# A change to a kernel

A Trainium2 kernel in raw Bass. Each change is traced through the code before it is run; then its result is given, and at the end why.

## The inputs

From the reference program:

~~~python
kernel_name = 'mk_adj_ffn_d2_adj_256_032f1b'
~~~

The reference program's inputs, by name, type and shape:

~~~text
x: float32 [128, 64, 256]
adj: int32 [128, 64, 64]
L0_gnn_W: float32 [256, 256]
L0_gnn_a: float32 [512, 1]
L0_ffn_router_w: float32 [8, 256]
L0_ffn_w1: float32 [8, 256, 256]
L0_ffn_b1: float32 [8, 256]
L0_ffn_w2: float32 [8, 256, 256]
L0_ffn_b2: float32 [8, 256]
L1_gnn_W: float32 [256, 256]
L1_gnn_a: float32 [512, 1]
L1_ffn_Wg: float32 [256, 8]
L1_ffn_bg: float32 [8]
L1_ffn_bias: float32 [8]
L1_ffn_W1: float32 [8, 256, 512]
L1_ffn_b1: float32 [8, 512]
L1_ffn_W2: float32 [8, 512, 256]
L1_ffn_b2: float32 [8, 256]
~~~

## The kernel

This version passes the check below. Parts that the changes do not touch are left out, as marked.

~~~python
import concourse.bass as bass
from concourse import mybir
from contextlib import ExitStack
F32 = mybir.dt.float32
F16 = mybir.dt.float16
BF16 = mybir.dt.bfloat16
I16 = mybir.dt.int16
I32 = mybir.dt.int32
U32 = mybir.dt.uint32
U8 = mybir.dt.uint8
ALU = mybir.AluOpType
ACT = mybir.ActivationFunctionType
AX = mybir.AxisListType
P = 128
GRAPHS = 128
NODES = 64
D = 256
KC = D // P
TOKENS = GRAPHS * NODES
TILES = TOKENS // P
WA = D + 2
GT = 8
GROUPS = TILES // GT
E = 8
TOPK = 2
SLOT = 256
ST = SLOT // P
SU = 4
MIXED = E // 2
PHASES = (1, TOPK)
BIG = [TOKENS * TOPK // SLOT // n for n in PHASES]
RUN = [n + MIXED for n in BIG]
KEYS = [n + ST * MIXED for n in BIG]
SLOTS = [n * m for n, m in zip(PHASES, RUN)]
STILES = [n * ST for n in SLOTS]
TURN = (SU, 2 * SU)
TURNS = [(n - 2) // m for n, m in zip(BIG, TURN)]
SV = SU * ST
AHEAD_G = 12
ROW = 2 * D + TOPK
RING = 2 * SU
EARLY = 7
HID = (256, 512)
NEG_BIG = -9000000000000000.0
EPS = 1e-5
# ... lines 46 to 49 left out
BATCH = 16
# ... lines 51 to 53 left out
ROOT_GUESS = 0x5F3759DF
def at(n):
    return n + AHEAD
def build(nc, x_in, adj, W_gnn, a_gnn, router, gate_b, gate_bias, w1, b1, w2, b2, out):
    ctx = ExitStack()
    with ctx:
        def sb(name, shape, dt=F32):
            return ctx.enter_context(nc.sbuf_tensor(name, shape, dt))
        def sem(name):
            return ctx.enter_context(nc.semaphore(name))
# ... lines 64 to 71 stand in the diff
        out_rows = out.rearrange("b n d -> (b n) d")
        X = sb("X", [P, TILES * D])
        WREG = sb("WREG", [P, E * 8 * HID[1]], F16)
        ident = sb("ident", [P, P])
        ident16 = sb("ident16", [P, P], F16)
# ... lines 77 to 101 left out
        stats = sb("stats", [P, TILES * 6])
# ... lines 103 to 105 left out
        col = {n: cols[:, k * TILES:(k + 1) * TILES] for k, n in enumerate(names)}
        pos_both = sb("pos_both", [P, PAIRS], I32)
        pos_i = [pos_both[:, k * TILES:(k + 1) * TILES] for k in range(TOPK)]
        gates = cols[:, names.index("w1") * TILES:(names.index("w1") + TOPK) * TILES]
        gather_row = sb("gather_row", [P, max(STILES)], U32)
        scatter_row = sb("scatter_row", [P, max(STILES)], U32)
# ... lines 112 to 118 left out
        arena = sb("arena", [P, 9888])
        used = [0]
        def carve(n, start=None):
            if start is not None:
                used[0] = start
            a = arena[:, used[0]:used[0] + n]
            used[0] += n
            assert used[0] <= 9888
            return a
# ... lines 128 to 133 left out
        a_rows = carve(2 * 2 * D)
        junk = carve(D)
        stage_w = sb("stage_w", [P, 2048])
        adj_sb = [b2_bc[:, 512 * k:512 * (k + 1)].bitcast(I32) for k in range(2)]
# ... lines 138 to 144 stand in the diff
        lg, lg2, pf, onesd = (carve(512, 0 if k == 0 else None) for k in range(4))
        big_a, big_b = ([carve(512) for f in range(TOPK)] for k in range(2))
        eqm, sc, M1, M2 = (carve(256, 9 * 512 if k == 0 else None).bitcast(F16) for k in range(4))
        cmp_t = carve(max(n * m for n, m in zip(PHASES, KEYS)) * E)
        cmp_small = carve(TOPK * E * E)
        msum = carve(256).bitcast(F16)
        past = carve(TOPK * (max(KEYS) + E))
        tmp_i = [carve(PAIRS).bitcast(I32) for k in range(2)]
        assert used[0] <= tables_at
        lanes, blocks = carve(P, tables_at).bitcast(BF16), carve(max(STILES)).bitcast(BF16)
# ... lines 155 to 166 stand in the diff
        bank = [ctx.enter_context(nc.psum_tensor(f"bank{k}", [P, 512], F32)) for k in range(8)]
        go = sem("go")
        pool_tick = sem("pool_tick")
        const_pool = sem("const_pool")
        const_ready = sem("const_ready")
        gnn_in = sem2("gnn_in")
        small_in = sem("small_in")
        b2_in = sem("b2_in")
        setup_dve = sem("setup_dve")
        setup_mm = sem("setup_mm")
        x_loaded = [sem(f"x_loaded_{k}") for k in range(4)]
        adj_loaded = [sem(f"adj_loaded_{k}") for k in range(2)]
        x_stored, gates_stored = sem("x_stored"), sem("gates_stored")
        weights_loaded = [sem2(f"weights_loaded_{k}") for k in range(2)]
# ... lines 181 to 203 stand in the diff
                    if s is not None:
                        eng.sem_inc(s, AHEAD)
        def loop_wait(eng, s, value):
            eng.wait_ge(s, value)
            eng.wait_ge(go, 1)
        def yT_copied(eng, L, i, q):
            if q % 4 == 3:
                loop_wait(eng, yT_act[L], at(i * 2 + q // 4 + 1))
# ... lines 212 to 216 left out
            def mark(self, ins):
                ins.then_inc(self.s, 1)
                self.n += 1
                return self.n
            def wait(self, n=None):
                loop_wait(self.eng, self.s, self.base + (self.n if n is None else n))
# ... lines 223 to 230 left out
        def cut(a, start, n):
            return a[:, start:start + n] if isinstance(start, int) else a[:, bass.ds(start, n)]
# ... lines 233 to 239 left out
        def xs(t, n=1):
            return cut(X, t * D, n * D)
        def one(name, t, n=1):
            return cut(cols, names.index(name) * TILES + t, n)
# ... lines 244 to 265 left out
        def phase(s, L, more=0):
            return [(n // RUN[L], n % RUN[L]) for n in range(s, min(s + more, SLOTS[L]))]
        def all_slots(eng, L, table, per, ahead, slot, apart=()):
# ... lines 269 to 282 left out
        def rows_of():
            return token_rows.rearrange("(t p) c -> p t c", p=P)
# ... lines 285 to 298 left out
        def _(sp):
# ... lines 300 to 339 left out
            for L in range(2):
                F = HID[L]
# ... lines 342 to 367 left out
                sp.wait_ge(E_mm[L], at(GROUPS))
                sp.dma_start(b2_bc[:], b2[L].rearrange("(one e) d -> one (e d)", one=1).to_broadcast([P, E * D])).then_inc(b2_in, 16)
                with sp.Fori(0, TILES // 16) as i:
                    for h in range(4):
# ... lines 372 to 383 stand in the diff
                        fetch_weights(E // 2 + j // 2, j % 2)
# ... lines 385 to 391 stand in the diff
                j = s % RING
                sp.wait_ge(row_done[1], at(s + 1))
                for a in range(ST):
                    sp.dma_start(first_rows[(ST * s + a) * P:(ST * s + a + 1) * P, :],
                                 token_row(ST * j + a, 0, ROW)).then_inc(kept(s)[0], 16)
            for s in range(SLOTS[1] - RING, SLOTS[1]):
                sp.wait_ge(*written(s))
        @block.gpsimd
        def _(pool):
# ... lines 401 to 436 left out
            def inverse_root(g):
                v, r, u = (one(n, g * GT, GT) for n in ("var", "rstd", "ta"))
                pool.wait_ge(var_ready[0], at(g + 1))
                for k in range(3):
# ... lines 441 to 443 left out
                    ins = nc.gpsimd.tensor_tensor(r, r, u, ALU.mult)
# ... lines 445 to 448 left out
            for L in range(2):
                F = HID[L]
                def cut_weights(e, k):
# ... lines 452 to 457 left out
                    loop_wait(pool, scaled[L], at(e * 4 + 2 * k + 2))
                    nc.gpsimd.tensor_tensor(lo, stage, hi, ALU.subtract).then_inc(split_done[L], 1)
# ... lines 460 to 462 left out
                def diagonal(g):
                    pool.wait_ge(Wh_ev[L], at(GT * g + GT))
# ... lines 465 to 480 stand in the diff
                                       allow_small_or_imprecise_dtypes=True).then_inc(tables_ready[L], 1)
                def low_part(e, k):
                    stage, hi, lo = weight_parts(L, e, k)
                    pool.wait_ge(high_ready[L], at(e * 2 + k + 1))
                    nc.gpsimd.tensor_tensor(lo, stage, hi, ALU.subtract).then_inc(split_done[L], 1)
                if L == 0:
# ... lines 487 to 500 left out
                    cut_weights(GROUPS - 1, 0)
                    cut_weights(GROUPS - 1, 1)
                    pool.wait_ge(setup_dve, 2)
                    one_hot_rows()
# ... lines 505 to 512 stand in the diff
                            low_part((g - 3) // 2, (g - 3) % 2)
                    for g in range(GROUPS - 3, GROUPS):
# ... lines 515 to 517 left out
                with pool.Fori(0, TILES // 16) as i:
                    for q in range(8):
                        loop_wait(pool, hi_ready[L], at(i * 8 + q + 1))
                        nc.gpsimd.tensor_tensor(y16_4[:, 2 * q:2 * q + 2, D:2 * D], y32_4[:, 2 * (q % 4):2 * (q % 4) + 2, :],
                                                y16_4[:, 2 * q:2 * q + 2, 0:D], ALU.subtract).then_inc(yl_ready[L], 1)
# ... lines 523 to 534 stand in the diff
                    if s >= RING:
                        pool.wait_ge(*(kept if s - RING < RUN[1] else written)(s - RING))
                    for a in range(ST):
                        nc.gpsimd.indirect_dma_start(
                            out=token_row(ST * j + a, 0, ROW), out_offset=None, in_=first_rows if f else token_rows,
                            in_offset=bass.IndirectOffsetOnAxis(ap=gather_row[:, ST * s + a:ST * s + a + 1], axis=0)
                        ).then_inc(rows_in[j], 16)
                def fetch_early(s):
                    j = s - RUN[1]
                    for a in range(ST):
                        nc.gpsimd.indirect_dma_start(
                            out=token_row(ST * (RING + j) + a, 0, ROW), out_offset=None, in_=token_rows,
                            in_offset=bass.IndirectOffsetOnAxis(ap=early_row[:, ST * j + a:ST * j + a + 1], axis=0)
# ... lines 548 to 559 left out
                if L == 0:
                    for t in range(STILES[0]):
                        if t == 0:
                            for t_ in range(AHEAD_G):
                                gather(t_)
                        if t + AHEAD_G < STILES[0]:
# ... lines 566 to 572 stand in the diff
                    pool.wait_ge(slots_ready[1], at(2))
                    for s in range(R, R + EARLY):
                        fetch_early(s)
                    phase_written()
                    pool.wait_ge(slots_ready[1], at(3))
# ... lines 578 to 586 left out
        def _(pe):
# ... lines 588 to 596 left out
            def turn_x(L, n, q):
                if L == 0:
# ... lines 599 to 605 stand in the diff
                        last = nc.tensor.transpose(bank[q % 2][:, (2 * a + c) * P:(2 * a + c + 1) * P],
                                                   xs(n * GT + 2 * q + a)[:, c * P:(c + 1) * P], ident[:])
                last.then_inc(xT_mm[L], 1)
            def project(L, n, q):
                pe.wait_ge(xT_ev[L], at(4 * n + q + 1))
# ... lines 611 to 641 left out
            for L in range(2):
                F = HID[L]
# ... lines 644 to 742 left out
                for g in range(PAIRS // BATCH):
                    pe.wait_ge(hot_ready[L], at(g + 1))
                    f = g * BATCH // TILES if L else 0
                    nt = STILES[L] // PHASES[L]
# ... lines 747 to 753 left out
                def turn_over(s, u, i):
# ... lines 755 to 761 stand in the diff
                    else:
                        loop_wait(pe, rows_in[u % RING], i * (16 * ST) + 16 * ST * (u // RING + 1))
                        source = [token_row(ST * (u % RING) + a, 0, D).bitcast(F16) for a in range(ST)]
# ... lines 765 to 769 left out
                def hidden(s, u, e):
                    loop_wait(pe, T_ev[L], at(s + 1))
                    width = SLOT // len(e)
                    for fc in range(FC):
                        for a, ea in enumerate(e):
# ... lines 775 to 777 left out
                            for kc in range(KC):
                                for wh, yh in ((0, 0), (0, 1), (1, 0)):
                                    tb = ((u % 2) * 4 + yh * KC + kc) * SLOT + a * width
# ... lines 781 to 803 left out
                first = of_slots(pe, slot_block, L, phase(0, L, 2), 8 * F)
# ... lines 805 to 811 left out
        def _(act):
            credit(act, by_act)
            A = nc.scalar.activation
# ... lines 815 to 818 left out
            def scale_rows(L, n, j):
# ... lines 820 to 823 left out
                if L == 1 and t == 4:
                    act.wait_ge(rstd_ready[1], at(2))
                act.wait_ge(Wh_mm[L], at(t + 1))
                A(Wh[n % 2][:, j * WA:(j + 1) * WA], Wh_bank(t), ACT.Identity,
                  scale=one("rstd", t), bias=minus_one[:]).then_inc(Wh_ev[L], 1)
            def diagonal(L, n):
                act.wait_ge(Wh_ev[L], at(GT * n + GT))
                act.wait_ge(E_mm[L], at(n))
# ... lines 832 to 843 stand in the diff
            def copy_probs(L, g):
                act.wait_ge(PT_mm[L], at(g + 1))
                act.wait_ge(H_mm[L], at(4 * g))
                for r in range(2):
                    pr = slice(r * NODES, (r + 1) * NODES)
                    ins = A(probsT.rearrange("p (t c) -> p t c", t=GT)[pr, :, r * NODES:(r + 1) * NODES],
                            bank[5][pr, :].rearrange("p (t j) -> p t j", t=GT), ACT.Copy)
                ins.then_inc(PT_ev[L], 1)
            def exp_of_rows(L, g, q):
                act.wait_ge(H_mm[L], at(4 * g + q + 1))
                act.wait_ge(x_done[L], at(4 * g + q - 1))
                A(elu_e[q % 2], bank[6 + q % 2][:], ACT.Exp, bias=plus_one[:]).then_inc(elu_exp[L], 1)
            def high_part(L, e, k):
                stage, hi, _ = weight_parts(L, e, k)
                act.wait_ge(weights_loaded[k][L], e * 16 + 16)
                A(hi, stage, ACT.Copy, scale=WSCALE)
                A(stage, stage, ACT.Copy, scale=WSCALE).then_inc(high_ready[L], 1)
# ... lines 861 to 882 stand in the diff
                        copy_xT(L, n, 0)
# ... lines 884 to 902 left out
                    if n < GROUPS:
                        scale_rows(L, n, 6)
                        scale_rows(L, n, 7)
# ... lines 906 to 918 stand in the diff
                def normalise(i, q):
                    p = i * 4 + q
                    loop_wait(act, yl_ready[L], at(p - 3))
                    for a in range(2):
                        t = 2 * p + a
                        b = (2 * q + a) * D
                        ins = A(y32[:, b:b + D], xs(t), ACT.Identity, scale=one("rs2", t), bias=one("nm2", t))
                    ins.then_inc(y_ready[L], 1)
# ... lines 927 to 956 left out
                if L == 0:
                    with act.Fori(0, TILES // 8) as i:
                        for v in range(8):
                            t = i * 8 + v
                            ins = A(xs(t), xs(t), ACT.Identity, scale=one("rstd", t), bias=one("nm2", t))
                        ins.then_inc(x_plus_y[L], 1)
                def activate(s, u, e):
                    loop_wait(act, h_mm[L], at(s + 1))
                    loop_wait(act, h_split[L], at(s - 1))
                    base = L * E * HID[0] // P
                    width = SLOT // len(e)
                    for fc in range(FC):
                        for a, ea in enumerate(e):
                            h0, b0 = ((u % 2) * 4 + fc) * SLOT + a * width, (fc % 2) * SLOT + a * width
# ... lines 971 to 987 stand in the diff
            credit(dve, by_dve)
            V = nc.vector
            ch = Chain(dve, own)
            tt, stt, ts = V.tensor_tensor, V.scalar_tensor_tensor, V.tensor_scalar
            stats3 = stats[:].rearrange("p (t s) -> p t s", s=6)
            def st(k):
                return stats3[:, :, k:k + 1].rearrange("p t one -> p (t one)")
            def router_setup():
                dve.wait_ge(const_ready, 3)
                dve.wait_ge(setup_mm, 3)
                ch.mark(V.tensor_copy(rt_sb[:, 0:KC * E], bank[4][:, 0:KC * E]))
                ch.wait()
                ch.mark(ts(rt_sb[:], rt_sb[:], WSCALE, None, ALU.mult))
                ch.wait()
                rt3 = rt_sb[:].rearrange("p (c e) -> p c e", e=E)
                rt16_3 = rt16[:].rearrange("p (c e) -> p c e", e=2 * E)
                ch.mark(V.tensor_copy(rt16_3[:, :, 0:E], rt3))
                ch.wait()
                tt(rt16_3[:, :, E:2 * E], rt3, rt16_3[:, :, 0:E], ALU.subtract).then_inc(setup_dve, 1)
            def centre_weights(L):
                dve.wait_ge(setup_mm, L + 1)
                for c in range(KC):
                    ch.mark(stt(wg(L, c, 0, D), bank[4][:, 0:D], -1.0 / D, wg(L, c, 0, D), ALU.mult, ALU.add))
                ch.wait()
                for c in range(KC):
                    for j in range(2):
                        ch.mark(stt(junk, wg(L, c, 0, D), 1.0, a_rows[:, (2 * L + j) * D:(2 * L + j + 1) * D], ALU.mult, ALU.mult,
                                    accum_out=wg(L, c, D + j, 1)))
                        ch.wait()
                dve.sem_inc(setup_dve, 1)
            ch.mark(V.memset(probsT, 0.0))
            centre_weights(0)
            def mean_var(L):
# ... lines 1021 to 1027 left out
                stt(col["var"], col["tc"], 1.0 / D, col["td"], ALU.mult, ALU.add).then_inc(var_ready[L], 1)
            def rstd_of(L, n, r, m):
                dve.wait_ge(sd_ready[L], at(n))
                ch.mark(V.reciprocal(col[r], col["sd"]))
                ch.wait()
                ch.mark(stt(col[m], col["mean"], -1.0, col[r], ALU.mult, ALU.mult))
# ... lines 1034 to 1080 stand in the diff
                    ch.wait()
                    ch.mark(stt(u, u, -0.5, v, ALU.mult, ALU.mult))
                    ch.wait()
                    ins = stt(r_, u, 1.5, r_, ALU.add, ALU.mult)
                    if k < 2:
                        ch.mark(ins)
                ins.then_inc(rstd_ready[1], 1)
# ... lines 1088 to 1109 left out
            def add_relu(L, g, q):
                t = g * GT + 2 * q
                dve.wait_ge(elu_exp[L], at(4 * g + q + 1))
                stt(xs(t, 2), bank[6 + q % 2][:], -1.0, xs(t, 2), ALU.max, ALU.add).then_inc(relu_added[L], 1)
            def add_exp(L, g, q):
                t = g * GT + 2 * q
                dve.wait_ge(elu_exp[L], at(4 * g + q + 1))
                dve.wait_ge(relu_added[L], at(4 * g + q + 1))
                stt(xs(t, 2), elu_e[q % 2], 1.0, xs(t, 2), ALU.min, ALU.add).then_inc(x_done[L], 1)
            def second_stats(L, g):
                dve.wait_ge(x_done[L], at(4 * g + 4))
                for t in range(g * GT, (g + 1) * GT):
                    bn(t)
            for L in range(2):
                F = HID[L]
                FC = F // P
                if L == 1:
# ... lines 1127 to 1140 stand in the diff
                    if L == 1 and g + 1 < GROUPS:
                        first_rstd((g + 1) * GT, GT)
# ... lines 1143 to 1184 stand in the diff
                mean_var(L)
                rstd_of(L, 1, "rs2", "nm2")
                if L == 0:
                    ch.mark(ts(col["rstd"], col["rs2"], 1.0, None, ALU.add))
                    ch.wait()
                V.memset(ex[:], 0.0).then_inc(rs2_ready[L], 1)
# ... lines 1191 to 1332 left out
                def gate_values(w1, w2):
                    dve.wait_ge(e2_ready[L], at(1))
                    ch.mark(ts(col["tc"], col["ta"], 1.0, None, ALU.add))
                    ch.wait()
                    ch.mark(V.reciprocal(w1, col["tc"]))
                    ch.wait()
                    return tt(w2, col["ta"], w1, ALU.mult)
                by_gate = gates[:].rearrange("p (t k) -> p k t", k=TOPK)
                dve.wait_ge(tables_ready[L], at(2))
                for g in range(PAIRS // BATCH):
                    f = g * BATCH // TILES if L else 0
                    nt = STILES[L] // PHASES[L]
# ... lines 1345 to 1347 left out
                    now = slice(g * BATCH, (g + 1) * BATCH)
# ... lines 1349 to 1357 left out
                    if L == 0:
                        ch.wait(here)
                        tt(lanes_g, lanes_g, per_pair(row_code[:, now].bitcast(BF16), P), ALU.mult).then_inc(hot_ready[L], 1)
                    elif f == 0:
                        ch.wait()
                        tt(blocks_g, blocks_g, codes_g, ALU.mult).then_inc(hot_ready[L], 1)
                    else:
                        ch.wait()
                        places_g = hot(block_hot[g % 2], wide)[:, :, nt:2 * nt, :]
                        first_place = place_code[:, g * BATCH - TILES:(g + 1) * BATCH - TILES]
# ... lines 1368 to 1374 stand in the diff
                small_to = adj_e
                ct = [cmp_t[0:1, f * keys * E:(f + 1) * keys * E].rearrange("p (s e) -> p s e", e=E) for f in range(ph)]
                cs = [cmp_small[0:1, f * E * E:(f + 1) * E * E].rearrange("p (s e) -> p s e", e=E) for f in range(ph)]
                to_slot, to_small = past[0:1, 0:ph * keys], past[0:1, TOPK * max(KEYS):TOPK * max(KEYS) + ph * E]
# ... lines 1379 to 1391 left out
                for f in range(ph):
                    ch.mark(V.tensor_reduce(to_small[:, f * E:(f + 1) * E], cs[f], AX.X, ALU.add))
                ch.wait()
                for f in range(ph):
                    ch.mark(tt(late[f], late[f], to_small[:, f * E:(f + 1) * E], ALU.add))
# ... lines 1397 to 1410 stand in the diff
                    ts(scatter_row[:, nt:2 * nt].bitcast(I32), codes[:, nt:2 * nt], 16, FIRST_CODE + TOKENS, ALU.arith_shift_right,
                       ALU.bitwise_xor).then_inc(slots_ready[L], 1)
                def copy_T(s, u):
                    loop_wait(dve, T_mm[L], at(s + 1))
                    loop_wait(dve, h_mm[L], at(s - 1))
                    V.tensor_copy(tT[:, (u % 2) * 4 * SLOT:(u % 2 + 1) * 4 * SLOT], bank[u % 2][:].bitcast(F16)).then_inc(T_ev[L], 1)
# ... lines 1417 to 1423 left out
                def copy_out(s, u, i, e):
# ... lines 1425 to 1428 left out
                    for a, ea in enumerate(e):
                        o0 = u % SU * ST * D + a * width
                        ins = stt(o_sb[:, o0:o0 + width].rearrange("p (a d) -> p a d", d=D),
# ... lines 1432 to 1484 left out
~~~

## The check

Each version is built for the chip and then run in the instruction-level simulator with its race detector on. The run must end, and the outputs must be finite and agree with the reference within bounds. A version can fail by a data race, a semaphore race, a deadlock, NaN or inf, wrong values, a read of memory that it has not written, or a refusal by the build. The simulator fills memory that was never written with NaN and refuses most reads of bytes that still belong to an earlier tile.

## Change 1, to the kernel above

~~~diff
--- before.py
+++ after.py
@@ -64,8 +64,8 @@
         def sem2(name):
             return [ctx.enter_context(nc.semaphore(f"{name}_{L}")) if single_layer.get(name, L) == L else None for L in range(2)]
         single_layer = {"pool_diag": 0, "pool_rstd": 0, "mask_ready": 0, "scaled": 0, "act_diag": 1, "rstd_ready": 1, "high_ready": 1, "x_plus_y": 0,
-                        "combined": 0, "gates_ready": 1, "row_done": 1, "low_mm": 1, "low_done": 1, "squares_done": 1, "mean_ready": 1}
-        table = nc.dram_tensor("split_tokens", (TOKENS, 2 * D), F16, kind="Internal").ap()
+                        "weighted": 0, "row_done": 1, "low_mm": 1, "low_done": 1}
+        table = nc.dram_tensor("split_tokens", (TOKENS, D + TOPK), F32, kind="Internal").ap()
         yslots = nc.dram_tensor("expert_outputs", (STILES[0] * P, D), F32, kind="Internal").ap()
         token_rows = nc.dram_tensor("token_rows", (TOKENS, ROW), F32, kind="Internal").ap()
         first_rows = nc.dram_tensor("first_rows", (RUN[1] * SLOT, ROW), F32, kind="Internal").ap()
@@ -138,7 +138,7 @@
         diag = b2_bc[:, 1024:1536]
         s1_up = b2_bc[:, 1536:1536 + GT]
         squared = [b2_bc[:, k * D:(k + 1) * D] for k in range(4)]
-        ring0 = WREG[:, 4 * 8 * HID[1]:].bitcast(F32)
+        chosen_by = [stats[:, k * STILES[0]:(k + 1) * STILES[0]] for k in range(TOPK)]
         y32 = carve(8 * D, 0)
         y16 = carve(16 * D).bitcast(F16)
         yT = carve(2 * 2 * D).bitcast(F16)
@@ -155,12 +155,16 @@
         lane_hot = [carve(P * BATCH // 2, 0 if h == 0 else None).bitcast(BF16) for h in range(2)]
         block_hot = [carve(max(STILES) * BATCH // 2).bitcast(BF16) for h in range(2)]
         assert used[0] <= 9 * 512
-        gat = carve(SV * D, 0).bitcast(F16)
+        gat = carve(SV * (D + TOPK), 0)
         tT = carve(2 * 2 * SLOT).bitcast(F16)
         hid = carve(2 * 4 * SLOT)
         hid_hi = carve(4 * SLOT).bitcast(F16)
         hid_lo = carve(4 * SLOT).bitcast(F16)
         o_sb = carve(SV * D)
+        picked = carve(SV)
+        part = carve(SV)
+        def gathered_row(u, start, n):
+            return gat[:, u * (D + TOPK) + start:u * (D + TOPK) + start + n]
         def token_row(k, start, n):
             return X[:, k * ROW + start:k * ROW + start + n]
         assert (RING + EARLY) * ST * ROW <= TILES * D
@@ -181,23 +185,25 @@
         y_stored = [sem2(f"y_stored_{k}") for k in range(4)]
         gathered = [sem(f"gathered_{k}") for k in range(SU)]
         stored = [sem(f"stored_{k}") for k in range(SU)]
-        y_gathered = [sem(f"y_gathered_{k}") for k in range(4)]
+        first_added = [sem(f"first_added_{k}") for k in range(2)]
+        both_added = [sem(f"both_added_{k}") for k in range(2)]
         rows_in = [sem(f"rows_in_{k}") for k in range(RING)]
-        early_in, early_from = y_gathered[0:(EARLY + 3) // 4], 16 * TOPK * TILES // 4
+        early_in, early_from = first_added, 16 * TILES // 2
         scattered = [sem(f"scattered_{k}") for k in range(RING)]
         row_stored = [(stored[k], 16 + 16 * (SLOTS[0] // SU)) for k in range(SU)] + [(x_loaded[k], 16 * (TILES // 16)) for k in range(RING - SU)]
         own = sem("dve_own")
+        picks_made = sem("picks_made")
         tables_ready, mask_ready, pool_diag, pool_rstd, scaled, split_done, yl_ready = by_pool = [sem2(n) for n in (
             "tables_ready", "mask_ready", "pool_diag", "pool_rstd", "scaled", "split_done", "yl_ready")]
         xT_mm, Wh_mm, E_mm, PT_mm, H_mm, yT_mm, logit_mm, rank_mm, inv_mm, T_mm, h_mm, o_mm, low_mm = by_pe = [sem2(n) for n in (
             "xT_mm", "Wh_mm", "E_mm", "PT_mm", "H_mm", "yT_mm", "logit_mm", "rank_mm", "inv_mm", "T_mm", "h_mm", "o_mm", "low_mm")]
-        (act_diag, exp_done, PT_ev, Wh_ev, elu_exp, xT_ev, y_ready, sd_ready, high_ready, e2_ready, h_act, x_plus_y, yT_act, low_done, squares_done) = by_act = [sem2(n) for n in (
+        (act_diag, exp_done, PT_ev, Wh_ev, elu_exp, xT_ev, y_ready, sd_ready, high_ready, e2_ready, h_act, x_plus_y, yT_act, low_done, weighted) = by_act = [sem2(n) for n in (
             "act_diag", "exp_done", "PT_ev", "Wh_ev", "elu_exp", "xT_ev", "y_ready", "sd_ready",
-            "high_ready", "e2_ready", "h_act", "x_plus_y", "yT_act", "low_done", "squares_done")]
-        (combined, var_ready, rstd_ready, sm_ready, norm_ready, relu_added, x_done, rs2_ready, hi_ready, yT_ev, gap_ready,
-         msum_ready, gates_ready, hot_ready, slots_ready, T_ev, h_high, h_split, o_ev, row_done, mean_ready) = by_dve = [sem2(n) for n in (
-            "combined", "var_ready", "rstd_ready", "sm_ready", "norm_ready", "relu_added", "x_done", "rs2_ready", "hi_ready",
-            "yT_ev", "gap_ready", "msum_ready", "gates_ready", "hot_ready", "slots_ready", "T_ev", "h_high", "h_split", "o_ev", "row_done", "mean_ready")]
+            "high_ready", "e2_ready", "h_act", "x_plus_y", "yT_act", "low_done", "weighted")]
+        (var_ready, rstd_ready, sm_ready, norm_ready, relu_added, x_done, rs2_ready, hi_ready, yT_ev, gap_ready,
+         msum_ready, gates_ready, hot_ready, slots_ready, T_ev, h_high, h_split, o_ev, row_done) = by_dve = [sem2(n) for n in (
+            "var_ready", "rstd_ready", "sm_ready", "norm_ready", "relu_added", "x_done", "rs2_ready", "hi_ready",
+            "yT_ev", "gap_ready", "msum_ready", "gates_ready", "hot_ready", "slots_ready", "T_ev", "h_high", "h_split", "o_ev", "row_done")]
         def credit(eng, sems):
             for pair in sems:
                 for s in pair:
@@ -372,12 +378,9 @@
                         sp.wait_ge(yl_ready[L], at(i * 8 + 2 * h + 2))
                         y4 = y16[:, 4 * h * 512:(4 * h + 4) * 512]
                         now = bass.ds(i * 16 + 4 * h, 4)
-                        if L == 0:
-                            sp.dma_start(table.rearrange("(t p) c -> p t c", p=P)[:, now, :],
-                                         y4.rearrange("p (t c) -> p t c", t=4)).then_inc(y_stored[h][L], 16)
-                        else:
-                            sp.dma_start(rows_of()[:, now, 0:D],
-                                         y4.bitcast(F32).rearrange("p (t c) -> p t c", t=4)).then_inc(y_stored[h][L], 16)
+                        rows_here = rows_of() if L else table.rearrange("(t p) c -> p t c", p=P)
+                        sp.dma_start(rows_here[:, now, 0:D],
+                                     y4.bitcast(F32).rearrange("p (t c) -> p t c", t=4)).then_inc(y_stored[h][L], 16)
                 if L == 1:
                     for j in range(2, E):
                         sp.wait_ge(low_mm[1], at(2 * (j - 2) + 2))
@@ -385,7 +388,7 @@
                 if L == 0:
                     for s in range(SLOTS[0]):
                         u = s % SU
-                        sp.wait_ge(o_ev[L], at(s + 1))
+                        sp.wait_ge(weighted[0], at(s + 1))
                         sp.dma_start(yslots[s * SLOT:(s + 1) * SLOT, :].rearrange("(a p) d -> p a d", p=P),
                                      o_sb[:, u * ST * D:(u + 1) * ST * D].rearrange("p (a d) -> p a d", a=ST)).then_inc(stored[u], 16)
             for s in range(RUN[1]):
@@ -465,16 +468,19 @@
                     pool.wait_ge(E_mm[L], at(g))
                     nc.gpsimd.tensor_tensor(diag.rearrange("p (t j) -> p t j", t=GT), rows(stacked_id[:], GT),
                                             bc(s_of(g, 1), NODES), ALU.mult).then_inc(pool_diag[L], 1)
-                def gather_outputs(g):
-                    for t in range(g * GT, (g + 1) * GT):
-                        if t >= 2 * GT and t % 2 == 0:
-                            pool.wait_ge(xT_mm[1], at((t - 2 * GT) // 2 + 1))
-                        for k in range(TOPK):
-                            o = (TOPK * (t % (2 * GT)) + k) * D
-                            nc.gpsimd.indirect_dma_start(
-                                out=ring0[:, o:o + D], out_offset=None, in_=yslots,
-                                in_offset=bass.IndirectOffsetOnAxis(ap=pos_i[k][:, t:t + 1].bitcast(U32), axis=0)
-                            ).then_inc(y_gathered[t // 4 % 4], 16)
+                def add_choice(k, h):
+                    landed = (first_added, both_added)[k][h % 2]
+                    if h >= 2:
+                        pool.wait_ge(landed, 64 * (h // 2))
+                    if k:
+                        pool.wait_ge(first_added[h % 2], 64 * (h // 2 + 1))
+                    elif h >= 4:
+                        pool.wait_ge(xT_mm[1], at(2 * (h - 3)))
+                    for t in range(4 * h, 4 * h + 4):
+                        nc.gpsimd.indirect_dma_start(
+                            out=xs(t), out_offset=None, in_=yslots,
+                            in_offset=bass.IndirectOffsetOnAxis(ap=pos_i[k][:, t:t + 1].bitcast(U32), axis=0),
+                            compute_op=ALU.add).then_inc(landed, 16)
                 def one_hot_rows():
                     for t_, n in ((lanes, P), (blocks, max(STILES))):
                         nc.gpsimd.iota(t_.rearrange("p (l t) -> p l t", t=2), pattern=[[1, n], [0, 2]], base=0, channel_multiplier=0,
@@ -505,8 +511,13 @@
                 else:
                     for u in range(SU):
                         pool.wait_ge(stored[u], 16 + 16 * (SLOTS[0] // SU))
+                    pool.wait_ge(x_plus_y[0], at(TILES // 8))
+                    add_choice(0, 0)
                     for g in range(GROUPS):
-                        gather_outputs(g)
+                        for h in range(2 * g, 2 * g + 2):
+                            if h + 1 < 2 * GROUPS:
+                                add_choice(0, h + 1)
+                            add_choice(1, h)
                         if g == 1:
                             one_hot_rows()
                         if g >= 3:
@@ -523,12 +534,14 @@
                 for h in range(4):
                     pool.wait_ge(y_stored[h][L], 16 + 16 * (TILES // 16))
                 pool.wait_ge(slots_ready[L], at(1))
+                pool.wait_ge(gates_stored, 16 + 16 * L)
                 def gather(t):
                     u = t % SV
                     if u % ST == 0 and t >= SV:
                         pool.wait_ge(T_mm[0], at(t // ST - SU + 1))
+                        pool.wait_ge(picks_made, 2 * ST * (t // ST - SU + 1))
                     nc.gpsimd.indirect_dma_start(
-                        out=gat[:, u * 512:(u + 1) * 512], out_offset=None, in_=table,
+                        out=gathered_row(u, 0, D + TOPK), out_offset=None, in_=table,
                         in_offset=bass.IndirectOffsetOnAxis(ap=gather_row[:, t:t + 1], axis=0)).then_inc(gathered[u // ST], 16)
                 def fetch(s):
                     f, j = s // RUN[1], s % RING
@@ -566,7 +579,6 @@
                             gather(t + AHEAD_G)
                 else:
                     pool.wait_ge(x_stored, 16 * GROUPS)
-                    pool.wait_ge(gates_stored, 16)
                     R = RUN[1]
                     for s in range(R):
                         fetch(s)
@@ -599,7 +611,7 @@
                     c = 2 * n + q // 2
                     pe.wait_ge(x_loaded[c % 4], 16 * (c // 4) + 16)
                 else:
-                    pe.wait_ge(combined[0], at(GT * n + 2 * q + 2))
+                    pe.wait_ge(both_added[q // 2], 64 * (n + 1))
                 pe.wait_ge(xT_ev[L], at(4 * n + q - 1))
                 for a in range(2):
                     for c in range(KC):
@@ -755,7 +767,7 @@
                     v = u % TURN[L]
                     if L == 0:
                         loop_wait(pe, gathered[u % SU], i * (16 * ST) + 16 * ST * (u // SU + 1))
-                        source = [gat[:, (u % SU * ST + a) * 512:(u % SU * ST + a + 1) * 512] for a in range(ST)]
+                        source = [gathered_row(u % SU * ST + a, 0, D).bitcast(F16) for a in range(ST)]
                     elif isinstance(s, int) and RUN[1] <= s < RUN[1] + EARLY:
                         pe.wait_ge(early_in[(s - RUN[1]) // 4], early_from + 16 * ST * min(4, EARLY - (s - RUN[1]) // 4 * 4))
                         source = [token_row(ST * (RING + s - RUN[1]) + a, 0, D).bitcast(F16) for a in range(ST)]
@@ -832,12 +844,6 @@
                 for j in range(GT):
                     A(diag[:, j * NODES:(j + 1) * NODES], stacked_id[:], ACT.Identity, scale=s_of(n, 1)[:, j:j + 1])
                 A(s1_up, s_of(n, 0), ACT.Identity, bias=plus_two[:]).then_inc(act_diag[L], 1)
-            def squares(g, h):
-                act.wait_ge(mean_ready[1], at(2 * g + h + 1))
-                act.wait_ge(squares_done[1], at(2 * g + h))
-                for t in range(g * GT + 4 * h, g * GT + 4 * h + 4):
-                    ins = A(squared[t % 4], xs(t), ACT.Square, bias=one("tb", t), accum_out=one("var", t))
-                ins.then_inc(squares_done[1], 1)
             def exponent(L, g):
                 act.wait_ge(sm_ready[L], at(g + 1))
                 A(scores, scores, ACT.Exp).then_inc(exp_done[L], 1)
@@ -861,22 +867,17 @@
             for L in range(2):
                 F = HID[L]
                 FC = F // P
-                if L == 1:
-                    squares(0, 0)
                 copy_xT(L, 0, 0)
                 copy_xT(L, 0, 1)
                 if L == 1:
                     for j in range(4):
                         scale_rows(L, 0, j)
-                    squares(0, 1)
                 copy_xT(L, 0, 2)
                 copy_xT(L, 0, 3)
                 for j in range(4 * L, GT):
                     scale_rows(L, 0, j)
                 if L == 1:
                     diagonal(L, 0)
-                    squares(1, 0)
-                    squares(1, 1)
                 for g in range(GROUPS):
                     n = g + 1
                     if n < GROUPS:
@@ -906,13 +907,8 @@
                     exp_of_rows(L, g, 1)
                     if n < GROUPS and L == 1:
                         diagonal(L, n)
-                    ahead = L == 1 and g + 2 < GROUPS
                     exp_of_rows(L, g, 2)
-                    if ahead:
-                        squares(g + 2, 0)
                     exp_of_rows(L, g, 3)
-                    if ahead:
-                        squares(g + 2, 1)
                 act.wait_ge(var_ready[L], at(1 if L else GROUPS + 1))
                 A(col["sd"], col["var"], ACT.Sqrt, bias=eps_col[:]).then_inc(sd_ready[L], 1)
                 act.wait_ge(rs2_ready[L], at(1))
@@ -971,17 +967,43 @@
                             ins = A(hid[:, h0:h0 + width], bank[2 + 2 * (u % 2) + fc // 2][:, b0:b0 + width],
                                     ACT.Gelu if L == 0 else ACT.Relu, bias=cut(b1T, ea * FC + (base + fc), 1), scale=1.0 / WSCALE)
                     ins.then_inc(h_act[L], 1)
+                def pick_gates(s, u, i):
+                    def choice(k, a):
+                        return cut(chosen_by[k], ST * s + a, 1)
+                    loop_wait(act, gathered[u % SU], i * (16 * ST) + 16 * ST * (u // SU + 1))
+                    for a in range(ST):
+                        r = u % SU * ST + a
+                        A(part[:, r:r + 1], gathered_row(r, D, 1), ACT.Identity, scale=choice(0, a)).then_inc(picks_made, 1)
+                    for a in range(ST):
+                        r = u % SU * ST + a
+                        loop_wait(act, picks_made, s * (2 * ST) + a + 1)
+                        A(picked[:, r:r + 1], gathered_row(r, D + 1, 1), ACT.Identity, scale=choice(1, a),
+                          bias=part[:, r:r + 1]).then_inc(picks_made, 1)
+                def weigh(s, u):
+                    loop_wait(act, o_ev[0], at(s + 1))
+                    loop_wait(act, picks_made, s * (2 * ST) + 2 * ST)
+                    for a in range(ST):
+                        r = u % SU * ST + a
+                        ins = A(o_sb[:, r * D:(r + 1) * D], o_sb[:, r * D:(r + 1) * D], ACT.Identity, scale=picked[:, r:r + 1])
+                    ins.then_inc(weighted[0], 1)
                 def slot(s, u, i, es):
+                    if L == 0:
+                        weigh(s, u)
                     if u + 2 < SLOTS[L]:
                         activate(s + 2, u + 2, es[2])
-                if L == 1:
-                    act.wait_ge(gates_ready[1], at(1))
-                    with nc.allow_non_contiguous_dma(reason="two gates at the end of each token's row"):
-                        act.dma_start(rows_of()[:, :, 2 * D:ROW], gates[:].rearrange("p (t k) -> p t k", k=TOPK)).then_inc(gates_stored, 16)
-                act.wait_ge(slots_ready[L], at(1))
+                    if L == 0 and u + 3 < SLOTS[L]:
+                        pick_gates(s + 3, u + 3, i)
+                act.wait_ge(gates_ready[L], at(1))
+                rows_here, last_column = (rows_of(), 2 * D) if L else (table.rearrange("(t p) c -> p t c", p=P), D)
+                with nc.allow_non_contiguous_dma(reason="two gates at the end of each token's row"):
+                    act.dma_start(rows_here[:, :, last_column:last_column + TOPK], gates[:].rearrange("p (t k) -> p t k", k=TOPK)).then_inc(gates_stored, 16)
+                act.wait_ge(slots_ready[L], at(1 if L else 2))
                 first = of_slots(act, slot_expert, L, phase(0, L, 2), 1)
                 for s in range(2):
                     activate(s, s, first[s])
+                if L == 0:
+                    for s in range(3):
+                        pick_gates(s, s, 0)
                 all_slots(act, L, slot_expert, 1, 2, slot)
         @block.vector
         def _(dve):
@@ -1034,47 +1056,34 @@
                 ch.wait()
             def bn(t):
                 ch.mark(V.bn_stats(stats[:, t * 6:(t + 1) * 6], xs(t)))
-            def add_outputs(g, h):
-                t0 = g * GT + 4 * h
-                dve.wait_ge(x_plus_y[0], at(TILES // 8))
-                dve.wait_ge(y_gathered[t0 // 4 % 4], 128 * (g // 2 + 1))
-                for k in range(TOPK):
-                    for t in range(t0, t0 + 4):
-                        o = (TOPK * (t % (2 * GT)) + k) * D
-                        ins = stt(xs(t), ring0[:, o:o + D], one(f"w{k + 1}", t), xs(t), ALU.mult, ALU.add,
-                                  **(dict(accum_out=one("mean", t)) if k else {}))
-                        if k:
-                            ins.then_inc(combined[0], 1)
-                    if k == 0:
-                        ch.mark(ins)
-                        ch.wait()
-                dve.wait_ge(combined[0], at(t0 + 4))
-                ts(one("tb", t0, 4), one("mean", t0, 4), -1.0 / D, None, ALU.mult).then_inc(mean_ready[1], 1)
             def first_stats(L, g, h):
+                if L == 1:
+                    dve.wait_ge(both_added[h], 64 * (g + 1))
                 for t in range(g * GT + 4 * h, g * GT + 4 * h + 4):
                     c = t // 4
-                    dve.wait_ge(x_loaded[c % 4], 16 * (c // 4) + 16)
+                    if L == 0:
+                        dve.wait_ge(x_loaded[c % 4], 16 * (c // 4) + 16)
                     bn(t)
-            def first_norm(L, g):
-                ch.wait()
-                b, c, d = (one(n, g * GT, GT) for n in ("tb", "tc", "td"))
-                ch.mark(tt(b, cut(st(1), g * GT, GT), cut(st(4), g * GT, GT), ALU.subtract))
-                ch.mark(tt(c, cut(st(2), g * GT, GT), cut(st(5), g * GT, GT), ALU.add))
+            def first_norm(L, first, n):
+                ch.wait()
+                b, c, d = (one(name, first, n) for name in ("tb", "tc", "td"))
+                ch.mark(tt(b, cut(st(1), first, n), cut(st(4), first, n), ALU.subtract))
+                ch.mark(tt(c, cut(st(2), first, n), cut(st(5), first, n), ALU.add))
                 ch.wait()
                 ch.mark(stt(d, b, 0.25, b, ALU.mult, ALU.mult))
                 ch.wait()
-                v, r = (one(n, g * GT, GT) for n in ("var", "rstd"))
+                v, r = (one(name, first, n) for name in ("var", "rstd"))
                 ch.mark(ts(c, c, 1.0 / D, EPS, ALU.mult, ALU.add))
                 ch.wait()
                 ch.mark(tt(v, c, d, ALU.add))
                 ch.wait()
-                ts(r.bitcast(I32), v.bitcast(I32), -0.5, float(ROOT_GUESS), ALU.mult, ALU.add).then_inc(var_ready[0], 1)
+                guess = ts(r.bitcast(I32), v.bitcast(I32), -0.5, float(ROOT_GUESS), ALU.mult, ALU.add)
+                if L == 0:
+                    guess.then_inc(var_ready[0], 1)
+                else:
+                    ch.mark(guess)
             def first_rstd(first, n):
                 v, r_, u = (one(c, first, n) for c in ("var", "rstd", "ta"))
-                dve.wait_ge(squares_done[1], at((first + n) // 4))
-                ch.mark(ts(v, v, 1.0 / D, EPS, ALU.mult, ALU.add))
-                ch.wait()
-                ch.mark(ts(r_.bitcast(I32), v.bitcast(I32), -0.5, float(ROOT_GUESS), ALU.mult, ALU.add))
                 for k in range(3):
                     ch.wait()
                     ch.mark(tt(u, r_, r_, ALU.mult))
@@ -1127,14 +1136,12 @@
                     ch.mark(V.memset(probsT, 0.0))
                 for g in range(2):
                     for h in range(2):
-                        if L == 1:
-                            add_outputs(g, h)
-                            if g == 0:
-                                first_rstd(4 * h, 4)
-                        else:
-                            first_stats(L, g, h)
-                    if L == 0:
-                        first_norm(L, g)
+                        first_stats(L, g, h)
+                        if L == 1 and g == 0:
+                            first_norm(L, 4 * h, 4)
+                            first_rstd(4 * h, 4)
+                    if L == 0 or g:
+                        first_norm(L, g * GT, GT)
                 for g in range(GROUPS):
                     ahead = g + 2 < GROUPS
                     soft(L, g)
@@ -1143,42 +1150,27 @@
                     if g:
                         add_relu(L, g - 1, 3)
                     if g:
-                        add_exp(L, g - 1, 2 + (L == 0))
+                        add_exp(L, g - 1, 3)
                     normalise_probs(L, g)
-                    if g and L == 1:
-                        add_exp(L, g - 1, 3)
                     if g:
                         second_stats(L, g - 1)
-                    if L == 0:
-                        if ahead:
-                            first_stats(L, g + 2, 0)
-                        add_relu(L, g, 0)
-                        add_exp(L, g, 0)
-                        if ahead:
-                            first_stats(L, g + 2, 1)
-                        add_relu(L, g, 1)
-                        add_exp(L, g, 1)
-                        if ahead:
-                            first_norm(L, g + 2)
-                        if g == 3:
-                            centre_weights(1)
-                        if g == 5:
-                            router_setup()
-                        add_relu(L, g, 2)
-                        add_exp(L, g, 2)
-                    else:
-                        if ahead:
-                            add_outputs(g + 2, 0)
-                        add_relu(L, g, 0)
-                        if ahead:
-                            add_outputs(g + 2, 1)
-                        add_relu(L, g, 1)
-                        add_exp(L, g, 0)
-                        add_relu(L, g, 2)
-                        add_exp(L, g, 1)
+                    if ahead:
+                        first_stats(L, g + 2, 0)
+                    add_relu(L, g, 0)
+                    add_exp(L, g, 0)
+                    if ahead:
+                        first_stats(L, g + 2, 1)
+                    add_relu(L, g, 1)
+                    add_exp(L, g, 1)
+                    if ahead:
+                        first_norm(L, (g + 2) * GT, GT)
+                    if L == 0 and g == 3:
+                        centre_weights(1)
+                    if L == 0 and g == 5:
+                        router_setup()
+                    add_relu(L, g, 2)
+                    add_exp(L, g, 2)
                 add_relu(L, GROUPS - 1, 3)
-                if L == 1:
-                    add_exp(L, GROUPS - 1, 2)
                 add_exp(L, GROUPS - 1, 3)
                 second_stats(L, GROUPS - 1)
                 ch.wait()
@@ -1368,7 +1360,7 @@
                         ch.mark(tt(places_g, blocks_g, per_pair(first_place.bitcast(BF16), nt), ALU.mult))
                         ch.wait()
                         tt(blocks_g, blocks_g, codes_g, ALU.mult).then_inc(hot_ready[L], 1)
-                    if L == 1 and g == 1:
+                    if g == 1:
                         gate_values(by_gate[:, 0, :], by_gate[:, 1, :]).then_inc(gates_ready[L], 1)
                 row0 = lambda a, n: a[0:1, :].rearrange("p (one e) -> p one e", one=1).to_broadcast([1, n, E])
                 key = lambda n: slot_key[L][0:1, 0:n].rearrange("p (s one) -> p s one", one=1).to_broadcast([1, n, E])
@@ -1397,14 +1389,19 @@
                 ch.wait()
                 ch.mark(ts(slot_expert[:, 0:ph * keys], to_slot, float(E - 1), None, ALU.min))
                 ch.mark(ts(slot_block[:, 0:ph * keys], to_slot, float(E - 1), float(8 * F), ALU.min, ALU.mult))
-                if L == 0:
-                    ch.mark(gate_values(col["w1"], col["w2"]))
                 ch.wait()
                 dve.wait_ge(inv_mm[L], at(PAIRS // BATCH))
                 nt = ST * RUN[L]
                 codes = bank[2][:, 0:nt * (2 * ph - 1)].bitcast(I32)
                 ts(gather_row[:, 0:nt].bitcast(I32), codes[:, 0:nt], 16, TOKENS - 1, ALU.arith_shift_right, ALU.bitwise_and).then_inc(slots_ready[L], 1)
-                if L == 1:
+                if L == 0:
+                    second = scatter_row[:, 0:nt].bitcast(I32)
+                    ch.mark(ts(second, codes, 30, 1, ALU.arith_shift_right, ALU.bitwise_and))
+                    ch.wait()
+                    ch.mark(V.tensor_copy(chosen_by[1], second))
+                    ch.wait()
+                    ts(chosen_by[0], chosen_by[1], -1.0, 1.0, ALU.mult, ALU.add).then_inc(slots_ready[0], 1)
+                else:
                     ts(early_row.bitcast(I32), codes[:, nt:nt + ST * EARLY], 16, TOKENS - 1, ALU.arith_shift_right,
                        ALU.bitwise_and).then_inc(slots_ready[L], 1)
                     ts(gather_row[:, nt:2 * nt].bitcast(I32), codes[:, 2 * nt:3 * nt], 16, PLACE_CODE - 1, ALU.arith_shift_right, ALU.bitwise_and)
~~~

### Trace

1. Hunks in order.
 - Semaphore table: `weighted` added, `combined`, `squares_done` and `mean_ready` dropped, `gates_ready` now on both layers; `table` becomes (8192, 258) F32.
 - `ring0` goes; `chosen_by` views `stats`.
 - `gat` grows to 8*258 words; `picked` and `part` are new.
 - `y_gathered` becomes `first_added` and `both_added`; the expression for `early_from` changes; `picks_made` is new.
 - sp: table store through an F32 view; yslots store waits `weighted`.
 - pool: `add_choice` accumulates by DMA into X; `gather` also waits `picks_made`; `gates_stored` wait moves.
 - pe: `both_added` wait, new source view.
 - act: squares go; `pick_gates`, `weigh` and a gates DMA come.
 - dve: bn statistics for both layers, reordered group loop, early gates, `chosen_by` computed.

2. Space. `gat` 2064, `tT` 1024, `hid` 2048, `hid_hi` 1024, `hid_lo` 1024, `o_sb` 2048 give 9232 words; `picked` and `part` end at 9248, below 9888. `chosen_by` takes 2*136 = 272 of 384 words of `stats`. The 16 extra words of `gat` enter `block_hot`, which PE reads for inv_mm. Gathers wait `slots_ready` at(1), and DVE sets that after `dve.wait_ge(inv_mm[L], at(PAIRS // BATCH))`. That overlap is ordered.

3. Table contents. sp writes columns 0:256 as F32 views of 512 halves, ACT writes 256:258 from `gates`. Does a gather see both? Pool waits all four `y_stored` and `gates_stored` 16 for L=0, 32 for L=1. Each layer issues one such DMA, so the counts match. `gathered_row(...,0,D).bitcast(F16)` is 512 halves, as PE had before. The DMA sits on the ACT queue with no cast, and 8192 short runs spread over 16 engines stay far under the 65,535 that the Trainium skill gives in "DMA: Bandwidth & Descriptors".

4. Gate values. `gate_values(by_gate[:, 0, :], by_gate[:, 1, :])` writes (t k) order, and the DMA reads `p (t k) -> p t k`. The w1 write is chained before `tt(w2...)`, which increments `gates_ready`. The users of `col["w1"]` (`add_outputs`) are gone.

5. Which choice. Does bit 30 mark the second choice? FIRST_CODE is in left-out lines. L=1 XORs the second-choice code with FIRST_CODE + TOKENS to reach the token row. With 8192 tokens and a bf16 code kept finite, FIRST_CODE = 8192 fits: first codes 0x2000-0x3fff, second 0x4000-0x5fff, so bf16 bit 14, fp32 bit 30, is the choice. An empty slot gives 0: token 0, scale 1 and 0, finite and never picked by `pos_i`. This is an inference, but a consistent one.

6. `chosen_by` timing. `second` is marked and waited, copied and waited, then the last ts raises `slots_ready[0]` to 2; ACT waits at(2). DVE still reads bank 2 after at(1) is out: can PE overwrite it? `hidden` writes banks 2-5 only after `T_ev`, produced by the DVE's later `copy_T`. Bank 2 is safe. L=1 bn_stats rewrites `stats` only after `both_added`, which follows the final `stored`, the last `weighted`, and hence every pick.

7. picks_made arithmetic. Slot s raises it from 4s to 4s+4. In `pick_gates`, a=0 waits 4s+1, a=1 waits 4s+2, covering the `part` write behind each bias. `weigh` waits 4s+4, so `picked` is not read stale. Trip 0: picks for 0, 1, 2 precede the loop; slot(0) picks 3; slot(64) picks 67; slot(65) is stopped by `u + 3 < SLOTS`. In a turn, u=3 picks u+3=6: gathered[2], i*32+64, correct for slot 4i+6. `picked` for s+4 is written at slot(s+1), after `weigh(s)` and behind the `picks_made` wait for the later `part` write of s+4.

8. Gather reuse. Tile t=8 is slot 4, and waits T_mm of slot 0 and picks_made 4, all of slot 0. Slot 67 waits 4*64. Could it starve? Picks 0 to 2 need only slots 0 to 2 gathered, plus activate(0) and activate(1), which need no ring reuse. Slot 4 follows. No cycle here.

9. weigh against the pipeline. ACT now waits `o_ev` at(s+1) before `activate(s + 2)`. If DVE or PE finished slot s only after slot s+2's activation, it would hang. Activation s+2 waits `h_split` at(s+1), meaning slot s only, and `hid` and T hold two slots, so output s needs h_act(s), perhaps s+1. The DVE slot order is left out, so this is the open risk. Nothing printed puts activation s+2 before output s.
 `o_sb` is weighed in place, sp stores after `weighted`, and `stored` guards reuse.

10. Accumulating DMAs. The Trainium skill warns ("DMA: Bandwidth & Descriptors") that an accumulate beside another access of the same bytes loses writes unless the earlier semaphore is waited. add_choice(0,h) starts after `x_plus_y[0]` at(8) and the final `stored`. add_choice(1,h) waits first_added[h%2] at 64*(h//2+1): h=0 64, h=7 256, h=15 512. Each chunk adds four times 16 = 64, and h-2 must have landed before h is issued, so no partial sum of another chunk meets the threshold. Issue is from GpSimd, as accumulation needs, with fp32 both sides here.

11. Readers of X. PE waits both_added[q//2] >= 64*(n+1), chunk 2n+q//2. DVE waits both_added[h] likewise. Both match.

12. Pool back-pressure. add_choice(0,4) waits xT_mm[1] at(2), group 0 q 0 and 1, needing only chunk 0. add_choice(0,h) generally wants chunk h-4 transposed, whose second add was issued earlier. DVE in group g wants chunk 2g+5; ahead of it lies (0,2g+6), wanting 4g+6, the first half of group g+1. PE needs chunk 2g+2, already added. PE's placement of that turn is left out; `copy_xT(L, n, 0)` sits early in ACT's group, which agrees.

13. early_in. first_added ends at 8*64 = 512 = 16*64//2. Slots 0-3 of EARLY add 128 and slots 4-6 add 96, as the PE formula says. Pool has already waited 512 on both.

14. L=1 norm. g=0 runs first_norm(4h,4) and first_rstd(4h,4), each raising rstd_ready[1]; ACT's t==4 wait of 2 holds. Group 1 gets first_norm(8,8) before the loop, then first_rstd in g=0. The guess is marked and first_rstd opens with `ch.wait()`. Variance comes from bn halves as in L=0, with EPS included once. The relu and exp order equals L=0's and each x_done wait of ACT is two behind.

15. Weighing up. No fault followed from the printed lines. The riskiest access is the second accumulate into `xs(t)`, closed by `pool.wait_ge(first_added[h % 2], 64 * (h // 2 + 1))`. The residue is a hang at ACT's new `o_ev` wait, or a different FIRST_CODE. The forecast is a pass.

Verdict before the run: it passes the check (chance of passing: 77 in 100).

### Result

The version passed the check.

## Why change 1 passed

A near version failed with a data race:

~~~text
RaceCondition: Single-core race (core 0)
READ(arena) without proper synchronization with prior op WRITE(arena) that updates gathered_0 to 48, but this READ only waited on gathered_0 >= 32. The prior op is SDMA packets on SWDGE queue 0 (qPoolDynamic) engines 0,1,2,3,4,5,6,7,8,9,10,11,12,13,14,15 (#8 on engine 0).
Prior Instruction I-1081 :  PL DMACopy out=[dt.float32@arena_set:[[9888, 128], [1, 258]]] in=[dt.float32@split_tokens_set:[[258, 8192], [1, 258]], dt.uint32@gather_row_set+8:[[144, 128], [1, 1]], R[Pool_last_index_1079]] queue=qPoolDynamic mode=Copy oob_is_err=True cce_op=AluOpType.bypass single_packet=False ant_dge_precooked=False  update:S[gathered_0]+=16
[cut]
~~~

From that version to this one (the hunks that bear on the fault; one other is left out):

~~~diff
--- before.py
+++ after.py
@@ -540,4 +540,5 @@
                     if u % ST == 0 and t >= SV:
                         pool.wait_ge(T_mm[0], at(t // ST - SU + 1))
+                        pool.wait_ge(picks_made, 2 * ST * (t // ST - SU + 1))
                     nc.gpsimd.indirect_dma_start(
                         out=gathered_row(u, 0, D + TOPK), out_offset=None, in_=table,
@@ -967,18 +968,21 @@
                                     ACT.Gelu if L == 0 else ACT.Relu, bias=cut(b1T, ea * FC + (base + fc), 1), scale=1.0 / WSCALE)
                     ins.then_inc(h_act[L], 1)
-                def weigh(s, u):
-                    def picks(k, a):
+                def pick_gates(s, u, i):
+                    def choice(k, a):
                         return cut(chosen_by[k], ST * s + a, 1)
-                    loop_wait(act, o_ev[0], at(s + 1))
+                    loop_wait(act, gathered[u % SU], i * (16 * ST) + 16 * ST * (u // SU + 1))
                     for a in range(ST):
                         r = u % SU * ST + a
-                        A(part[:, r:r + 1], gathered_row(r, D, 1), ACT.Identity, scale=picks(0, a)).then_inc(weighed, 1)
+                        A(part[:, r:r + 1], gathered_row(r, D, 1), ACT.Identity, scale=choice(0, a)).then_inc(picks_made, 1)
                     for a in range(ST):
                         r = u % SU * ST + a
-                        loop_wait(act, weighed, s * (2 * ST) + a + 1)
-                        A(picked[:, r:r + 1], gathered_row(r, D + 1, 1), ACT.Identity, scale=picks(1, a), bias=part[:, r:r + 1]).then_inc(weighed, 1)
+                        loop_wait(act, picks_made, s * (2 * ST) + a + 1)
+                        A(picked[:, r:r + 1], gathered_row(r, D + 1, 1), ACT.Identity, scale=choice(1, a),
+                          bias=part[:, r:r + 1]).then_inc(picks_made, 1)
+                def weigh(s, u):
+                    loop_wait(act, o_ev[0], at(s + 1))
+                    loop_wait(act, picks_made, s * (2 * ST) + 2 * ST)
                     for a in range(ST):
                         r = u % SU * ST + a
-                        loop_wait(act, weighed, s * (2 * ST) + ST + a + 1)
                         ins = A(o_sb[:, r * D:(r + 1) * D], o_sb[:, r * D:(r + 1) * D], ACT.Identity, scale=picked[:, r:r + 1])
                     ins.then_inc(weighted[0], 1)
@@ -988,4 +992,6 @@
                     if u + 2 < SLOTS[L]:
                         activate(s + 2, u + 2, es[2])
+                    if L == 0 and u + 3 < SLOTS[L]:
+                        pick_gates(s + 3, u + 3, i)
                 act.wait_ge(gates_ready[L], at(1))
                 rows_here, last_column = (rows_of(), 2 * D) if L else (table.rearrange("(t p) c -> p t c", p=P), D)
@@ -996,4 +1002,7 @@
                 for s in range(2):
                     activate(s, s, first[s])
+                if L == 0:
+                    for s in range(3):
+                        pick_gates(s, s, 0)
                 all_slots(act, L, slot_expert, 1, 2, slot)
         @block.vector
~~~

The easy place to break is the gather ring. Each row in `gat` now carries two gates that ACT reads, while PE reads only the 256 token columns. Tile 8 (slot 4) lands on the rows of slot 0. In the near version its gather waited only on `T_mm[0]`, which covers PE's reads. `weigh` read the gates later, after `o_ev`.

The message shows this. I-1081 writes `[1, 258]` at the start of `arena` and takes `gathered_0` to 48, the first DMA of slot 4. The read had waited only for 32, which is slot 0's data. The reader's id is cut; it is likely the ACT read of a gate column.

Here `pick_gates` reads the gates after its own `gathered` wait and counts four `picks_made` per slot. `pool.wait_ge(picks_made, 2 * ST * (t // ST - SU + 1))` asks for 4 at tile 8, so every read of slot 0's gates is complete before the refill. Picking three slots ahead keeps that wait from depending on the output of the slot being replaced.

The deciding rule comes from the message: an overwrite must be ordered with every reader, and a wait for the old data does not do that.

The other risk, accumulating into X, is kept by `pool.wait_ge(first_added[h % 2], 64 * (h // 2 + 1))`.

On a chip. No chip run of this version is shown, and a pass in the simulator leaves that open.

The trace in hindsight. The forecast was right. Steps 7 and 8 decided it: four increments per slot, a wait of 4 at tile 8 and of 256 at slot 67. Step 10 closed the accumulate order, with thresholds 64, 256 and 512 for chunks 0, 7 and 15. The last step ranked the second accumulate as the riskiest access, while the near version broke at the ring, which the trace had also closed. Step 5 guessed FIRST_CODE, and steps 9 and 12 leaned on left-out slot and PE order. The pass settles for the simulator that ACT's `o_ev` wait does not hang, and that the choice bit gives values within the bounds.

To carry over. When a second engine starts to read new columns of a ring-buffered row, check that the refill waits for that engine's reads too, and that this wait can be met before the refilled data is needed.
